# Gated quantized context product, then gated layer-norm FFN, with residual adds

A Trainium2 kernel in raw Bass, and a series of changes to it. Each change is traced through the code, then its result is given.

The kernel works on eight row tiles (`MT`) and four 512-column chunks (`NC`) per batch, and each context chunk arrives as eight granules (`NG`). Context granules are scaled on scalar, rounded on vector and centered into `A2`; the first 24 are centered by vector and raise `a2_first`, the later ones by scalar and raise `a2_ready`. Normalised, quantized row tiles are transposed by sync into `A1T`; PE multiplies them with `A2` into four PSUM banks `Y`, and vector's `take1` adds the result to `X`, while column and row sums correct for the zero points. A second layer norm is split into two fp16 halves and multiplied with `KW`, whose bytes serve before that as staging space `far`. Semaphore counts alone order the five queues, so each wait must be met by work that does not stand behind it.

## The inputs

The reference program's inputs, by name, type and shape:

~~~text
x: float32 [2, 1024, 2048]
ctx_4096: float32 [2, 2048, 2048]
g_xattn: float32 [1]
g_ffn: float32 [1]
L0_xattn_x1_scale: float32 [1]
L0_xattn_x1_zp: float32 [1]
L0_xattn_x2_scale: float32 [1]
L0_xattn_x2_zp: float32 [1]
L0_ffn_kernel: bool [2048, 2048]
L0_ffn_scale: float32 []
~~~

## The kernel

This version passes the check below.

~~~python
from contextlib import ExitStack
import concourse.bass as bass
from concourse import mybir
def gated_quant_ffn_kernel(nc, x, ctx_in, g_attn, g_ffn, x1_scale, x1_zp, x2_scale, x2_zp, kw, kw_scale, out):
    F32, BF16, F16, F8, U8 = (mybir.dt.float32, mybir.dt.bfloat16, mybir.dt.float16,
                              mybir.dt.float8e4, mybir.dt.uint8)
    ALU, ACT = mybir.AluOpType, mybir.ActivationFunctionType
    AX = mybir.AxisListType
    B, S, D = x.shape
    K = ctx_in.shape[1]
    P = 128
    MT = S // P
    KT = K // P
    W = 512
    NC = D // W
    UK = W // P
    GK = 2
    NG = KT // GK
    EXC = round(D * 0.8)
    INH = -4.0
    EPS = 1e-5
    HS = 1024.0
    MAGIC = 1.5 * 2.0 ** 23
    QMAX = 255.0
    x_t = x.rearrange("b (m p) n -> b m p n", p=P)
    out_t = out.rearrange("b (m p) n -> b m p n", p=P)
    ctx_t = ctx_in.rearrange("b (t p) n -> b p t n", p=P)
    kw_t = kw.rearrange("(t p) n -> p t n", p=P)
    st = ExitStack()
    with st:
        def sb(name, shape, dt):
            return st.enter_context(nc.sbuf_tensor(name, shape, dt))
        def pb(name, shape, dt):
            return st.enter_context(nc.psum_tensor(name, shape, dt))
        def sem(name):
            return st.enter_context(nc.semaphore(name))
        X = sb("X", [P, MT, D], F32)
        A1T = sb("A1T", [P, KT, MT, P], BF16)
        A2 = sb("A2", [P, 2, KT, W], BF16)
        KW = sb("KW", [P, KT, D], F8)
        XT = sb("XT", [P, 2, NC, 2, UK, P], F16)
        stage = sb("stage", [P, 4, GK, W], F32)
        uf = sb("uf", [P, 2, W], F32)
        a1 = sb("a1", [P, 2, W], BF16)
        xn = sb("xn", [P, W], F32)
        hl = sb("hl", [P, 2, 2, W], F16)
        uw = XT[:, :, :, :, :, :].rearrange("p a c h t q -> p (a c h t q)").bitcast(F32)\
            .rearrange("p (a n) -> p a n", n=D)
        aw = [uf[:, :, :].rearrange("p a n -> p (a n)").bitcast(BF16),
              hl[:, :, :, :].rearrange("p a h n -> p (a h n)").bitcast(BF16)]
        acc = sb("acc", [P, GK, W], F16)
        sums = [acc[:, :, :],
                xn[:, :].bitcast(F16).rearrange("p (a n) -> p a n", a=GK)]
        ones = sb("ones", [P, P], F16)
        bn = sb("bn", [P, 2, NC, 6], F32)
        mv1 = sb("mv1", [P, 2, 2], F32)
        mv2 = sb("mv2", [P, 2, 2], F32)
        w1 = sb("w1", [P, 2, 4], F32)
        w2 = sb("w2", [P, 2, 4], F32)
        rs1 = sb("rs1", [P, 2, NC], F32)
        rsum = sb("rsum", [P, 1], F32)
        beta = sb("beta", [P, MT], F32)
        par = sb("par", [P, 32], F32)
        ksc = sb("ksc", [P, 1], F32)
        gate_t = sb("gate_t", [P, 1], F32)
        pcon = sb("pcon", [P, 4], F32)
        CONSTS = 6
        Y = [pb(f"Y{i}", [P, W], F32) for i in range(4)]
        corr = pb("corr", [P, NC, W], F32)
        kw_u8 = KW[:, :, :].bitcast(U8)
        KH = KT // 2
        far = KW[:, :, :].rearrange("p t n -> p (t n)").bitcast(F32)\
            .rearrange("p (s a n) -> p s a n", a=GK, n=W)
        NEAR, FAR = 4, 8
        ROUND = NEAR + FAR
        def in_far(g):
            return isinstance(g, int) and g < 2 * ROUND and g % ROUND >= NEAR
        def staged(g):
            return far[:, g % ROUND - NEAR] if in_far(g) else stage[:, g % NEAR]
        (S1, S2, Z1, Z2, GA, GF, KS, R1, R2, C1, C2, D1, D2, N1, N2, TA, TF, AL, AD1, AD2, AK,
         AF) = range(22)
        def pc(i):
            return par[:, i:i + 1]
        scale_in = sem("scale_in")
        gain_in = sem("gain_in")
        x_first = [sem(f"x_first{m}") for m in range(MT)]
        x_next = [sem(f"x_next{i}") for i in range(2)]
        ctx_arrived = [sem(f"ctx_arrived{i}") for i in range(4)]
        far_arrived = [sem(f"far_arrived{i}") for i in range(FAR)]
        kw_in = [sem(f"kw_in{i}") for i in range(2)]
        out_stored = [sem(f"out_stored{i}") for i in range(2)]
        const_ready = sem("const_ready")
        const_step = sem("const_step")
        tanh_ready = sem("tanh_ready")
        par_step = sem("par_step")
        recip_ready = sem("recip_ready")
        center_ready = sem("center_ready")
        par_ready = sem("par_ready")
        kw_ready = sem("kw_ready")
        c_scaled = sem("c_scaled")
        c_rounded = sem("c_rounded")
        a2_first = sem("a2_first")
        a2_ready = sem("a2_ready")
        first_sums = sem("first_sums")
        acc_ready = sem("acc_ready")
        acc_zeroed = sem("acc_zeroed")
        corr_raw = sem("corr_raw")
        corr_ready = sem("corr_ready")
        bn1_parts = sem("bn1_parts")
        var1_ready = sem("var1_ready")
        w1_ready = sem("w1_ready")
        u_scaled = sem("u_scaled")
        u_rounded = sem("u_rounded")
        a1_ready = sem("a1_ready")
        a1_turned = [sem(f"a1_turned{i}") for i in range(2)]
        rsum_ready = sem("rsum_ready")
        beta_ready = sem("beta_ready")
        bn2_parts = sem("bn2_parts")
        var2_ready = sem("var2_ready")
        w2_ready = sem("w2_ready")
        hi_ready = sem("hi_ready")
        xn_ready = sem("xn_ready")
        lo_ready = sem("lo_ready")
        xt_turned = [sem(f"xt_turned{i}") for i in range(2)]
        y_ready = sem("y_ready")
        pre_ready = sem("pre_ready")
        y_taken = sem("y_taken")
        pool_step = sem("pool_step")
        block = st.enter_context(nc.Block())
        half = MT // 2
        first_groups = [(0, 0), (0, 1), (1, 0), (0, 2), (1, 1), (1, 2), (0, 3), (1, 3), (0, 4), (0, 5), (0, 6),
                        (0, 7), (1, 4), (1, 5), (1, 6), (1, 7)]
        def g1(b, c, m):
            if b == 0 and c < 2:
                return first_groups.index((c, m))
            return b * 2 * MT * NC + c * MT + m
        def g2(b, m, q):
            return (2 * b + 1) * MT * NC + NC * m + q
        def a2_users_done(C):
            b, c = divmod(C, NC)
            return g1(b, c, MT - 1) + 1
        def units(L, q=0):
            return L if isinstance(L, int) and L < MT else L * NC + (q - MT * (NC - 1))
        WARM = {(0, 1): 75, (1, 0): 40}
        def a2(n):
            return (a2_first, n) if isinstance(n, int) and n <= 3 * NG else (a2_ready, n - 3 * NG)
        def a1_turns(L, q=0):
            if isinstance(L, int) and L < MT:
                return 16 * (L // 2)
            return L * (8 * NC) + (16 * (q // 2) - 8 * NC * MT + 8 * MT)
        def xt_turns(b, T, q):
            return T * (8 * NC) + (8 * NC * MT * b + 16 * (q // 2))
        PRE_SPANS = [{2: (0, 3), 3: (3, 4)}, {1: (0, 2), 2: (2, 3), 3: (3, 4)}]
        PRES = [MT * len(spans) for spans in PRE_SPANS]
        LO, HI = 2, MT - 2
        def kw_factor(t):
            return 1.0 if (t + 1) * P <= EXC else INH if t * P >= EXC else ksc[:, :]
        def slots(eng, slot):
            for m in range(LO):
                slot(m, m)
            with eng.Fori(0, (HI - LO) // 2) as i:
                m = i * 2 + LO
                slot(m, LO)
                slot(m + 1, LO + 1)
            for m in range(HI, MT):
                slot(m, m)
        @block.sync
        def _(sp):
            def load_x(m):
                sp.dma_start(X[:, m, :], x_t[0, m]).then_inc(x_first[m], 16)
            def load_ctx(g, j=None):
                C, jj = divmod(g, NG)
                b, c = divmod(C, NC)
                if g >= ROUND:
                    sp.wait_ge(*a2(g - NEAR + 1 if g >= 2 * ROUND + NEAR else g - ROUND + 1))
                arrived = far_arrived[g % ROUND - NEAR] if in_far(g) else ctx_arrived[g % NEAR]
                sp.dma_start(staged(g), ctx_t[b, :, jj * GK:(jj + 1) * GK, c * W:(c + 1) * W])\
                    .then_inc(arrived, 16)
            def load_kw(h):
                sp.wait_ge(*a2(2 * ROUND))
                sp.dma_start(kw_u8[:, h * KH:(h + 1) * KH, :], kw_t[:, h * KH:(h + 1) * KH, :])\
                    .then_inc(kw_in[h], 16)
            def turn_tile(L):
                sp.wait_ge(a1_ready, units(L) + 1)
                sp.dma_start_transpose(A1T[:, :, L, :], aw[L % 2]).then_inc(a1_turned[L % 2], 16)
            def turn_a1(L, m, q):
                sp.wait_ge(a1_ready, units(L, q) + 1)
                sp.dma_start_transpose(A1T[:, q * UK:(q + 1) * UK, m, :], a1[:, q % 2])\
                    .then_inc(a1_turned[q % 2], 16)
            def turn_hl(b, T, q, p):
                if q == 0 and (not isinstance(T, int) or b or T >= 2):
                    sp.wait_ge(y_ready, T * NC + (g2(b, 0, 0) - NC) if not isinstance(T, int) or T >= 2
                               else g2(b - 1, MT - 2 + T, NC - 1) + 1)
                sp.wait_ge(lo_ready, T * NC + (b * MT * NC + q + 1))
                sp.dma_start_transpose(XT[:, p, q].rearrange("p h t c -> p (h t) c"),
                                       hl[:, q % 2].rearrange("p h n -> p (h n)"))\
                    .then_inc(xt_turned[q % 2], 16)
            load_x(0)
            sp.wait_ge(scale_in, 16 * 4)
            load_x(1)
            for i, t in ((GA, g_attn), (GF, g_ffn), (KS, kw_scale)):
                sp.dma_start(pc(i), t.rearrange("(a b) -> a b", a=1).broadcast_to([P, 1])).then_inc(gain_in, 16)
            for g in range(4, 8):
                load_ctx(g)
            turn_tile(0)
            load_ctx(8)
            load_ctx(9)
            load_x(2)
            load_ctx(10)
            load_ctx(11)
            turn_tile(1)
            load_ctx(12)
            load_ctx(13)
            load_x(3)
            load_ctx(14)
            load_ctx(15)
            turn_tile(2)
            load_x(4)
            load_x(5)
            turn_tile(3)
            load_x(6)
            load_x(7)
            turn_tile(4)
            load_ctx(16)
            load_ctx(17)
            for L in (5, 6, 7):
                turn_tile(L)
                load_ctx(2 * L + 8)
                load_ctx(2 * L + 9)
            for g in range(24, 28):
                load_ctx(g)
            load_kw(0)
            for g in range(28, 32):
                load_ctx(g)
            load_kw(1)
            for g in range(32, 36):
                load_ctx(g)
            for q in range(NC):
                turn_hl(0, 0, q, 0)
            def store_out(b, m, par_):
                sp.wait_ge(y_taken, g2(b, m, NC - 1) + 1)
                sp.dma_start(out_t[b, m], X[:, m, :]).then_inc(out_stored[par_], 16)
            def stored(b, m, p):
                return 16 * (b * half) + 8 * (m - p + 2)
            def load_next(m, p):
                sp.wait_ge(out_stored[p], stored(0, m, p))
                sp.dma_start(X[:, m, :], x_t[1, m]).then_inc(x_next[p], 16)
            def turn_steps(b, m, s, q):
                if s < MT - 1:
                    if q == 0:
                        turn_hl(b, m + 1, 0, (s + 1) % 2)
                    if q < NC - 1:
                        turn_hl(b, m + 1, q + 1, (s + 1) % 2)
            def slot0(m, s):
                for q in range(NC):
                    turn_steps(0, m, s, q)
                    if s < LO:
                        load_ctx(4 * NG + NC * (s + 1) + q)
                    elif s < HI and q < 2:
                        load_ctx(5 * NG + NC + 2 * (s - LO) + q)
                    if s >= 1 and q == 0:
                        store_out(0, m - 1, (s - 1) % 2)
                    if s >= 1 and q == 1:
                        load_next(m - 1, (s - 1) % 2)
                    if s >= 2:
                        turn_a1(m + (MT - 2), m - 2, q)
            for m in range(MT):
                slot0(m, m)
            store_out(0, MT - 1, 1)
            turn_a1(2 * MT - 2, MT - 2, 0)
            turn_a1(2 * MT - 2, MT - 2, 1)
            load_next(MT - 1, 1)
            turn_a1(2 * MT - 2, MT - 2, 2)
            turn_a1(2 * MT - 2, MT - 2, 3)
            for q in range(NC):
                turn_a1(2 * MT - 1, MT - 1, q)
            for g in range(6 * NG + 4, 8 * NG):
                load_ctx(g)
            for q in range(NC):
                turn_hl(1, 0, q, 0)
            def slot1(m, s):
                for q in range(NC):
                    turn_steps(1, m, s, q)
                    if s >= 1 and q == 0:
                        p = (s - 1) % 2
                        sp.wait_ge(out_stored[p], stored(1, m - 3, p))
                        store_out(1, m - 1, p)
            for m in range(MT):
                slot1(m, m)
            sp.wait_ge(out_stored[1], stored(1, MT - 3, 1))
            for q, cols in ((NC - 2, slice(0, D - W)), (NC - 1, slice(D - W, D))):
                sp.wait_ge(y_taken, g2(1, MT - 1, q) + 1)
                sp.dma_start(out_t[1, MT - 1, :, cols], X[:, MT - 1, cols]).then_inc(out_stored[1], 16)
            sp.wait_ge(out_stored[0], 16 * MT)
            sp.wait_ge(out_stored[1], 16 * (MT + 1))
        @block.gpsimd
        def _(pool):
            nc.gpsimd.memset(ones[:, :], 1.0).then_inc(const_ready, 1)
            for i, v in enumerate((EPS, -0.5, HS, -HS)):
                nc.gpsimd.memset(pcon[:, i:i + 1], v).then_inc(const_ready, 1)
            nc.gpsimd.memset(ksc[:, :], 1.0).then_inc(const_step, 1)
            pool.wait_ge(const_step, 1)
            nc.gpsimd.affine_select(out=ksc[:, :], in_=ksc[:, :], compare_op=ALU.is_ge, fill=INH,
                                    base=EXC % P - 1, pattern=[[0, 1]], channel_multiplier=-1)\
                .then_inc(const_ready, 1)
            pool.wait_ge(const_ready, CONSTS)
            pool.wait_ge(recip_ready, 1)
            gt = nc.gpsimd.tensor_tensor
            def rstd1(L, p):
                pool.wait_ge(var1_ready, L + 1)
                if not isinstance(L, int) or L:
                    pool.wait_ge(w1_ready, L)
                w = w1[:, p]
                gt(w[:, 0:1], mv1[:, p, 1:2], pcon[:, 0:1], ALU.add).then_inc(pool_step, 1)
                yield
                gt(w[:, 1:2], w[:, 0:1], pcon[:, 1:2], ALU.pow).then_inc(pool_step, 1)
                yield
                if not isinstance(L, int) or L >= 2:
                    pool.wait_ge(u_scaled, units(L - 2, 3 if not isinstance(L, int) or L >= MT + 2 else 0) + 1)
                gt(w[:, 2:3], w[:, 1:2], pc(R1), ALU.mult).then_inc(pool_step, 1)
                yield
                gt(w[:, 0:1], w[:, 2:3], mv1[:, p, 0:1], ALU.mult).then_inc(pool_step, 1)
                yield
                gt(w[:, 3:4], pc(Z1), w[:, 0:1], ALU.subtract).then_inc(w1_ready, 1)
            def rstd2(T, p):
                pool.wait_ge(var2_ready, T + 1)
                if not isinstance(T, int) or T:
                    pool.wait_ge(w2_ready, T)
                w = w2[:, p]
                gt(w[:, 0:1], mv2[:, p, 1:2], pcon[:, 0:1], ALU.add).then_inc(pool_step, 1)
                yield
                gt(w[:, 1:2], w[:, 0:1], pcon[:, 1:2], ALU.pow).then_inc(pool_step, 1)
                yield
                if not isinstance(T, int) or T >= 2:
                    pool.wait_ge(hi_ready, T * NC - NC)
                    pool.wait_ge(lo_ready, T * NC - NC)
                gt(w[:, 2:3], w[:, 1:2], pcon[:, 2:3], ALU.mult).then_inc(pool_step, 1)
                yield
                gt(w[:, 0:1], w[:, 1:2], pcon[:, 3:4], ALU.mult).then_inc(pool_step, 1)
                yield
                gt(w[:, 3:4], w[:, 0:1], mv2[:, p, 0:1], ALU.mult).then_inc(w2_ready, 1)
            def run(base, gen, n0):
                k = n0
                for _ in gen:
                    k += 1
                    pool.wait_ge(pool_step, base + k)
            def summed(*js):
                for c, j in js:
                    if j == 1:
                        if c >= 2:
                            pool.wait_ge(corr_raw, c - 1)
                    else:
                        pool.wait_ge(first_sums, c * (NG - 1) + j - 1)
                    pool.wait_ge(*a2(c * NG + j + 1))
                    left = sums[c % 2] if j > 1 else A2[:, c % 2, 0:GK, :]
                    gt(sums[c % 2], left, A2[:, c % 2, j * GK:(j + 1) * GK, :], ALU.add).then_inc(first_sums, 1)
            todo = [(c, j) for c in range(NC) for j in range(1, NG)]
            run(0, rstd1(0, 0), 0)
            ahead, done = (0, 2, 4, 3, 2, 0, 1, 1), 0
            for L in range(1, MT):
                summed(*todo[done:done + ahead[L]])
                done += ahead[L]
                run(4 * L, rstd1(L, L % 2), 0)
            summed(*todo[done:])
            for T in range(2):
                run(4 * (MT + T), rstd2(T, T), 0)
            at = 4 * (MT + 2)
            def slot0(m, s):
                base = m * 8 + (at if s == 0 else at - 4 - 4 * (s - HI if s > HI else 0))
                if s < HI:
                    run(base, rstd2(m + 2, s % 2), 0)
                if s >= 1:
                    run(base, rstd1(m + (MT - 1), (s - 1) % 2), 4 if s < HI else 0)
            slots(nc.gpsimd, slot0)
            at += 4 * (HI + MT - 1)
            run(at, rstd1(2 * MT - 1, 1), 0)
            at += 4
            for T in range(2):
                run(at + 4 * T, rstd2(MT + T, T), 0)
            at += 8
            with nc.gpsimd.Fori(0, HI // 2) as i:
                for p in range(2):
                    run(i * 8 + at, rstd2(i * 2 + (MT + 2 + p), p), 4 * p)
        @block.scalar
        def _(act):
            for i, t in ((S1, x1_scale), (S2, x2_scale), (Z1, x1_zp), (Z2, x2_zp)):
                act.dma_start(pc(i), t.rearrange("(a b) -> a b", a=1).broadcast_to([P, 1])).then_inc(scale_in, 16)
            for g in range(4):
                act.dma_start(stage[:, g], ctx_t[0, :, g * GK:(g + 1) * GK, 0:W]).then_inc(ctx_arrived[g], 16)
            act.wait_ge(scale_in, 16 * 4)
            act.wait_ge(recip_ready, 1)
            def ctx_scale(g, s):
                if in_far(g):
                    act.wait_ge(far_arrived[g % ROUND - NEAR], 16 * (g // ROUND + 1))
                    src = staged(g)
                else:
                    act.wait_ge(ctx_arrived[s], 16 * (g // ROUND + 1) if isinstance(g, int) and g < 2 * ROUND
                                else (g - s) * 4 + (16 - 4 * 2 * FAR))
                    src = stage[:, s]
                nc.scalar.activation(src, src, ACT.Relu, bias=pc(Z2), scale=pc(R2)).then_inc(c_scaled, 1)
            def ctx_center(g, s, slot, j):
                act.wait_ge(c_rounded, g + 1)
                nc.scalar.activation(A2[:, slot, bass.ds(j * GK, GK), :], stage[:, s], ACT.Identity,
                                     bias=pc(N2)).then_inc(a2_ready, 1)
            def a2_free(C):
                if C >= 2:
                    act.wait_ge(y_ready, a2_users_done(C - 2))
                    if C - 2 < NC:
                        act.wait_ge(first_sums, (NG - 1) * (C - 1))
                    else:
                        act.wait_ge(acc_ready, NG * (C - 1 - NC))
            def scale(*gs):
                for g in gs:
                    ctx_scale(g, g % 4)
            def center(*gs):
                for g in gs:
                    C, j = divmod(g, NG)
                    if j == 0:
                        a2_free(C)
                    ctx_center(g, g % 4, C % 2, j)
            def quantized(C):
                g = C * NG
                center(*range(g, g + 4))
                scale(*range(g + 4, g + 8))
                center(*range(g + 4, g + 8))
            def tile_scale(L):
                act.wait_ge(w1_ready, L + 1)
                if L >= 2:
                    act.wait_ge(a1_ready, L - 1)
                nc.scalar.activation(uw[:, L % 2], X[:, L, :], ACT.Relu, bias=w1[:, L % 2, 3:4],
                                     scale=w1[:, L % 2, 2:3]).then_inc(u_scaled, 1)
            def tile_center(L):
                act.wait_ge(u_rounded, L + 1)
                if L >= 2:
                    act.wait_ge(a1_turned[L % 2], a1_turns(L))
                    act.wait_ge(beta_ready, L - 1)
                nc.scalar.activation(aw[L % 2], uw[:, L % 2], ACT.Identity, bias=pc(N1),
                                     accum_out=rs1[:, L % 2, 0:1]).then_inc(a1_ready, 1)
            def u_scale(L, q, p, m):
                if q == 0:
                    act.wait_ge(w1_ready, L + 1)
                act.wait_ge(a1_ready, units(L, q) - 1 if q >= 2 or not isinstance(L, int) or L > MT else MT)
                nc.scalar.activation(uf[:, q % 2], X[:, m, q * W:(q + 1) * W], ACT.Relu,
                                     bias=w1[:, p, 3:4], scale=w1[:, p, 2:3]).then_inc(u_scaled, 1)
            def u_center(L, q, p):
                act.wait_ge(u_rounded, units(L, q) + 1)
                act.wait_ge(a1_turned[q % 2], a1_turns(L, q))
                if q == 0:
                    act.wait_ge(beta_ready, L - 1)
                nc.scalar.activation(a1[:, q % 2], uf[:, q % 2], ACT.Identity, bias=pc(N1),
                                     accum_out=rs1[:, p, q:q + 1]).then_inc(a1_ready, 1)
            def ln1_tile(L):
                m, p = L % MT, L % 2
                u_scale(L, 0, p, m)
                for q in range(1, NC):
                    u_scale(L, q, p, m)
                    u_center(L, q - 1, p)
                u_center(L, NC - 1, p)
            def hi(b, T, q, p):
                if q == 0:
                    act.wait_ge(w2_ready, T + (b * MT + 1))
                if not isinstance(T, int) or b or T or q >= 2:
                    act.wait_ge(xt_turned[q % 2], xt_turns(b, T, q))
                nc.scalar.activation(hl[:, q % 2, 0], X[:, T, q * W:(q + 1) * W], ACT.Identity,
                                     bias=w2[:, p, 3:4], scale=w2[:, p, 2:3]).then_inc(hi_ready, 1)
            def convert_kw(*tiles):
                for t in tiles:
                    act.wait_ge(kw_in[t // KH], 16)
                    nc.scalar.activation(KW[:, t, :], kw_u8[:, t, :], ACT.Copy, scale=kw_factor(t),
                                         saturate=False).then_inc(kw_ready, 1)
            scale(0, 1, 2, 3)
            tile_scale(0)
            scale(4)
            act.wait_ge(gain_in, 16 * 3)
            nc.scalar.activation(par[:, TA:TF + 1], par[:, GA:GF + 1], ACT.Tanh).then_inc(tanh_ready, 1)
            act.wait_ge(center_ready, 1)
            tile_center(0)
            scale(5, 6, 7)
            tile_scale(1)
            scale(8, 9)
            tile_center(1)
            scale(10, 11)
            tile_scale(2)
            scale(12, 13)
            tile_center(2)
            scale(14, 15)
            tile_scale(3)
            tile_center(3)
            tile_scale(4)
            for L in range(4, MT):
                if L + 1 < MT:
                    tile_scale(L + 1)
                tile_center(L)
            scale(*range(16, 28))
            quantized(3)
            convert_kw(*range(0, KT - 4))
            for q in range(NC):
                hi(0, 0, q, 0)
                convert_kw(KT - 4 + q)
            hi(0, 1, 0, 1)
            def split_steps(b, m, s, q):
                if q < NC - 1:
                    if s < MT - 1:
                        hi(b, m + 1, q + 1, (s + 1) % 2)
                elif s < MT - 2:
                    hi(b, m + 2, 0, s % 2)
            def slot0(m, s):
                for q in range(NC):
                    split_steps(0, m, s, q)
                    if s >= 2:
                        u_scale(m + (MT - 2), q, s % 2, m - 2)
                    if s < LO:
                        scale(4 * NG + NC * s + q)
                        center(4 * NG + NC * s + q)
                        if s == LO - 1 and q == NC - 1:
                            a2_free(NC + 1)
                    elif s < HI and q in (1, 2):
                        j = (m - LO) * 2 + (q - 1)
                        sg = (5 * NG + 2 * (s - LO) + q - 1) % 4
                        ctx_scale(j + 5 * NG, sg)
                        ctx_center(j + 5 * NG, sg, 1, j)
                    if s >= 2:
                        u_center(m + (MT - 2), q, s % 2)
            slots(nc.scalar, slot0)
            scale(*range(6 * NG, 6 * NG + 4))
            ln1_tile(2 * MT - 2)
            ln1_tile(2 * MT - 1)
            quantized(6)
            scale(*range(7 * NG, 7 * NG + 4))
            quantized(7)
            for q in range(NC):
                hi(1, 0, q, 0)
            hi(1, 1, 0, 1)
            def slot1(m, s):
                for q in range(NC):
                    split_steps(1, m, s, q)
            slots(nc.scalar, slot1)
        @block.tensor
        def _(pe):
            pe.wait_ge(const_ready, CONSTS)
            def product1(b, c, m):
                C, y, L = b * NC + c, g1(b, c, m), b * MT + m
                if m:
                    pe.wait_ge(*a2(NG * (C + 1)))
                if b == 0:
                    pe.wait_ge(a1_turned[m % 2], a1_turns(m) + 16)
                else:
                    for q in (NC - 2, NC - 1):
                        pe.wait_ge(a1_turned[q % 2], a1_turns(L, q) + 16)
                if y >= 4:
                    pe.wait_ge(y_taken, y - 3)
                for t in range(KT):
                    if m == 0 and t % GK == 0:
                        pe.wait_ge(*a2(NG * C + t // GK + 1))
                    last = nc.tensor.matmul(Y[y % 4][:, :], A1T[:, t, m, :], A2[:, C % 2, t, :],
                                            start=(t == 0), stop=(t == KT - 1))
                last.then_inc(y_ready, 1)
            def column_sums(C):
                if C >= NC:
                    pe.wait_ge(pre_ready, PRES[0])
                    pe.wait_ge(acc_ready, NG * (C + 1 - NC))
                else:
                    pe.wait_ge(first_sums, (NG - 1) * (C + 1))
                for t in range(GK):
                    src = acc[:, t, :] if C >= NC else sums[C % 2][:, t]
                    last = nc.tensor.matmul(corr[:, C % NC, :], ones[:, :], src,
                                            start=(t == 0), stop=(t == GK - 1))
                last.then_inc(corr_raw, 1)
            def product2(b, m, q, p):
                for t in range(KT):
                    if isinstance(m, int) and m == 0 and q == 0 and t % UK == 0:
                        u = t // UK
                        pe.wait_ge(xt_turned[u % 2], xt_turns(b, m, u) + 16)
                    for h in range(2):
                        last = nc.tensor.matmul(Y[q % 4][:, :], XT[:, p, t // UK, h, t % UK, :],
                                                KW[:, t, q * W:(q + 1) * W],
                                                start=(t == 0 and h == 0), stop=(t == KT - 1 and h == 1))
                last.then_inc(y_ready, 1)
            def keep_warm(n):
                for _ in range(n):
                    nc.tensor.matmul(corr[:, NC - 1, 0:P], ones[:, :], ones[:, :], start=True, stop=True)
            pe.wait_ge(*a2(4))
            keep_warm(110)
            for c, m in first_groups:
                if (c, m) in WARM:
                    keep_warm(WARM[c, m])
                product1(0, c, m)
                if (c, m) in ((1, half - 1), (1, half)):
                    column_sums(0 if m < half else 1)
            for b in range(B):
                for c in range(2 if b == 0 else 0, NC):
                    for m in range(MT):
                        product1(b, c, m)
                        if m == 0 and b * NC + c > NC:
                            column_sums(b * NC + c)
                        if m == 0 and b == 0:
                            column_sums(c)
                def slot(m, s):
                    for q in range(NC):
                        pe.wait_ge(y_taken, m * NC + (g2(b, 0, q) - 3))
                        if q == 0 and s == 0:
                            if b == 0:
                                pe.wait_ge(kw_ready, KT)
                        elif q == 0:
                            for i in (NC - 2, NC - 1):
                                pe.wait_ge(xt_turned[i % 2], xt_turns(b, m, i) + 16)
                        if not isinstance(m, int):
                            nc.tensor.matmul(corr[:, NC - 1, 0:1], ones[:, :], ones[:, 0:1], start=True, stop=True)
                        product2(b, m, q, s % 2)
                    if b == 0 and s == LO - 1:
                        column_sums(NC)
                slots(nc.tensor, slot)
        @block.vector
        def _(dve):
            n = [0]
            def step(ins):
                n[0] += 1
                ins.then_inc(par_step, 1)
                dve.wait_ge(par_step, n[0])
            ts, tt = nc.vector.tensor_scalar, nc.vector.tensor_tensor
            dve.wait_ge(scale_in, 16 * 4)
            nc.vector.reciprocal(par[:, R1:R2 + 1], par[:, S1:S2 + 1]).then_inc(recip_ready, 1)
            def centers():
                z, c, d, ng = (par[:, i:i + 2] for i in (Z1, C1, D1, N1))
                step(ts(c, z, 0.0, QMAX, ALU.max, ALU.min))
                step(ts(c, c, MAGIC, None, ALU.add))
                step(ts(ng, c, -1.0, None, ALU.mult))
                step(ts(c, c, -MAGIC, None, ALU.add))
                tt(d, c, z, ALU.subtract).then_inc(center_ready, 1)
            def gains():
                dve.wait_ge(center_ready, 1)
                dve.wait_ge(gain_in, 16 * 3)
                dve.wait_ge(tanh_ready, 1)
                step(ts(pc(AL), pc(TA), pc(S1), pc(S2), ALU.mult, ALU.mult))
                step(ts(par[:, AD1:AD2 + 1], par[:, D1:D2 + 1], pc(AL), None, ALU.mult))
                ts(pc(AK), pc(AD1), pc(D2), float(K), ALU.mult, ALU.mult).then_inc(par_ready, 1)
                ts(pc(AF), pc(TF), pc(KS), 1.0 / HS, ALU.mult, ALU.mult).then_inc(par_ready, 1)
                dve.wait_ge(par_ready, 2)
            def gate(t):
                nc.vector.memset(t, 0.0)
            def stats(src, k, mv, parts, count, var_ready):
                if not isinstance(count, int) or count > 1:
                    dve.wait_ge(var_ready, count - 1)
                gate(mv)
                for q in range(NC):
                    last = nc.vector.bn_stats(bn[:, k, q], src[:, q * W:(q + 1) * W])
                last.then_inc(parts, 1)
                dve.wait_ge(parts, count)
                gate(gate_t[:, :])
                nc.vector.bn_aggr(mv, bn[:, k]).then_inc(var_ready, 1)
            def stats1(L, m, p, first=None):
                if first is not None:
                    dve.wait_ge(x_first[first], 16)
                else:
                    dve.wait_ge(x_next[p], (m - p) * 8 + 16)
                if not isinstance(L, int) or L >= 2:
                    dve.wait_ge(w1_ready, L - 1)
                stats(X[:, m], 0, mv1[:, p], bn1_parts, L + 1, var1_ready)
            def stats2(b, T, p):
                if isinstance(T, int):
                    dve.wait_ge(y_taken, g1(b, NC - 1, T) + 1)
                if not isinstance(T, int) or b or T >= 2:
                    dve.wait_ge(w2_ready, T + (b * MT - 1))
                    dve.wait_ge(lo_ready, T * NC + (b * MT - 1) * NC)
                stats(X[:, T], 1, mv2[:, p], bn2_parts, T + (b * MT + 1), var2_ready)
            def u_round(L, q):
                dve.wait_ge(u_scaled, units(L, q) + 1)
                ts(uf[:, q % 2], uf[:, q % 2], QMAX, MAGIC, ALU.min, ALU.add).then_inc(u_rounded, 1)
            def row_beta(L, m, p):
                if isinstance(L, int) and L < MT:
                    dve.wait_ge(a1_ready, L + 1)
                    src = rs1[:, p, 0:1]
                else:
                    dve.wait_ge(a1_ready, units(L, NC - 1) + 1)
                    dve.wait_ge(beta_ready, L)
                    nc.vector.reduce_sum(rsum[:, :], rs1[:, p], axis=AX.X).then_inc(rsum_ready, 1)
                    dve.wait_ge(rsum_ready, L - (MT - 1))
                    src = rsum[:, :]
                ts(beta[:, bass.ds(m, 1)], src, pc(AD2), pc(AK), ALU.mult, ALU.add).then_inc(beta_ready, 1)
            def tile_round(L):
                dve.wait_ge(u_scaled, L + 1)
                ts(uw[:, L % 2], uw[:, L % 2], QMAX, MAGIC, ALU.min, ALU.add).then_inc(u_rounded, 1)
            def ctx_round(g, s):
                dve.wait_ge(c_scaled, g + 1)
                src = staged(g) if isinstance(g, int) else stage[:, s]
                ts(src, src, QMAX, MAGIC, ALU.min, ALU.add).then_inc(c_rounded, 1)
            def rounded(*gs):
                for g in gs:
                    ctx_round(g, g % 4)
            def centered(*gs):
                for g in gs:
                    C, j = divmod(g, NG)
                    if j == 0 and C == 2:
                        dve.wait_ge(y_ready, a2_users_done(0))
                        dve.wait_ge(first_sums, NG - 1)
                    dve.wait_ge(c_rounded, g + 1)
                    ts(A2[:, C % 2, j * GK:(j + 1) * GK, :], staged(g), pc(N2), None, ALU.add)\
                        .then_inc(a2_first, 1)
            def acc_zero(C):
                dve.wait_ge(corr_raw, C)
                nc.vector.memset(acc[:, :, :], 0.0).then_inc(acc_zeroed, 1)
                dve.wait_ge(acc_zeroed, C + 1 - NC)
            def ctx_sum(g, slot, j):
                dve.wait_ge(*a2(g + 1))
                if not isinstance(g, int) or g > NC * NG:
                    dve.wait_ge(acc_ready, g - NC * NG)
                tt(acc[:, :, :], acc[:, :, :], A2[:, slot, bass.ds(j * GK, GK), :], ALU.add)\
                    .then_inc(acc_ready, 1)
            def summed(*gs):
                for g in gs:
                    ctx_sum(g, g // NG % 2, g % NG)
            def ctx_granule(g):
                C, j = divmod(g, NG)
                if j == 0:
                    acc_zero(C)
                ctx_round(g, g % 4)
                if j:
                    summed(g - 1)
                if j == NG - 1:
                    summed(g)
            def scale_corr(C):
                dve.wait_ge(corr_raw, C + 1)
                cc = corr[:, C % NC, :]
                ts(cc, cc, pc(AD1), None, ALU.mult).then_inc(corr_ready, 1)
            def pre(b, c, m):
                first, end = PRE_SPANS[b][c]
                dve.wait_ge(corr_ready, b * NC + end)
                dve.wait_ge(beta_ready, b * MT + m + 1)
                if first < c:
                    dve.wait_ge(y_taken, g1(b, c - 1, m) + 1)
                xs = X[:, m, first * W:end * W]
                cs = corr[:, first:end, :].rearrange("p c n -> p (c n)")
                nc.vector.scalar_tensor_tensor(xs, xs, beta[:, m:m + 1], cs, ALU.add, ALU.add)\
                    .then_inc(pre_ready, 1)
            def take1(b, c, m):
                y = g1(b, c, m)
                if c in PRE_SPANS[b]:
                    dve.wait_ge(pre_ready, b * PRES[0] + MT * sorted(PRE_SPANS[b]).index(c) + m + 1)
                dve.wait_ge(y_ready, y + 1)
                xs = X[:, m, c * W:(c + 1) * W]
                nc.vector.scalar_tensor_tensor(xs, Y[y % 4][:, :], pc(AL), xs, ALU.mult, ALU.add)\
                    .then_inc(y_taken, 1)
            def take2(b, m, q):
                dve.wait_ge(y_ready, m * NC + (g2(b, 0, q) + 1))
                xs = X[:, m, q * W:(q + 1) * W]
                nc.vector.scalar_tensor_tensor(xs, Y[q % 4][:, :], pc(AF), xs, ALU.mult, ALU.add)\
                    .then_inc(y_taken, 1)
            def lo(b, T, q, p):
                tu = T * NC + (b * MT * NC + q)
                if q == 0:
                    dve.wait_ge(w2_ready, T + (b * MT + 1))
                if not isinstance(T, int) or b or T or q:
                    dve.wait_ge(lo_ready, tu)
                ts(xn[:, :], X[:, T, q * W:(q + 1) * W], mv2[:, p, 0:1], w2[:, p, 2:3],
                   ALU.subtract, ALU.mult).then_inc(xn_ready, 1)
                dve.wait_ge(xn_ready, tu + 1)
                dve.wait_ge(hi_ready, tu + 1)
                tt(hl[:, q % 2, 1], xn[:, :], hl[:, q % 2, 0], ALU.subtract).then_inc(lo_ready, 1)
            def groups(b, c, ms, beside=lambda m: None):
                ms = list(ms)
                if c in PRE_SPANS[b]:
                    pre(b, c, ms[0])
                for m, after in zip(ms, ms[1:] + [None]):
                    beside(m)
                    if after is not None and c in PRE_SPANS[b]:
                        pre(b, c, after)
                    take1(b, c, m)
            def beside_chunk(C, sums, ahead):
                g = C * NG
                rounds = {2: [g + 4], 3: [g + 5, g + 6], 4: [g + 7]}
                if ahead:
                    rounds.update({6: [g + 8, g + 9], 7: [g + 10, g + 11]})
                adds = {1: [g, g + 1], 2: [g + 2], 3: [g + 3], 4: [g + 4], 5: [g + 5], 6: [g + 6], 7: [g + 7]}
                def beside(m):
                    if sums and m == 0:
                        acc_zero(C)
                    rounded(*rounds.get(m, ()))
                    if sums:
                        summed(*adds.get(m, ()))
                return beside
            def stats_of(L):
                stats1(L, L, L % 2, first=L)
            stats_of(0)
            centers()
            def both(*gs):
                for g in gs:
                    rounded(g)
                    centered(g)
            both(0, 1, 2, 3)
            tile_round(0)
            stats_of(1)
            both(4, 5, 6, 7)
            tile_round(1)
            both(8, 9)
            gains()
            for L in range(2):
                row_beta(L, L, L)
            stats_of(2)
            both(10, 11)
            tile_round(2)
            both(12, 13)
            stats_of(3)
            row_beta(2, 2, 0)
            both(14, 15)
            taken = {3: 2, 4: 2, 5: 2, 6: 1, 7: 1}
            done = 0
            for L in range(3, MT):
                tile_round(L)
                if L == 3:
                    stats_of(4)
                if L + 2 < MT:
                    stats_of(L + 2)
                if L > 3:
                    row_beta(L - 1, L - 1, (L - 1) % 2)
                for c, m in first_groups[done:done + taken[L]]:
                    take1(0, c, m)
                done += taken[L]
            row_beta(7, 7, 1)
            for i, (c, m) in enumerate(first_groups[done:first_groups.index((1, half))]):
                take1(0, c, m)
                rounded(16 + 2 * i, 17 + 2 * i)
            plan = {half: ([24, 25], [16, 17, 18, 19]), half + 1: ([26, 27], [20, 21, 22, 23])}
            def third_chunk(m):
                if m in plan:
                    centered(*plan[m][1])
                    rounded(*plan[m][0])
            groups(0, 1, range(half, MT), third_chunk)
            for c in range(3):
                scale_corr(c)
            groups(0, 2, range(MT), beside_chunk(3, sums=False, ahead=False))
            def last_chunk(b):
                scale_corr(b * NC + NC - 1)
                def split(m):
                    if 0 < m <= 2:
                        stats2(b, m - 1, m - 1)
                    if m >= MT - NC:
                        lo(b, 0, m - (MT - NC), 0)
                groups(b, NC - 1, range(MT), split)
                lo(b, 1, 0, 1)
            last_chunk(0)
            def split_steps(b, m, s, q):
                if s < MT - 2 and q == 2:
                    stats2(b, m + 2, s % 2)
                if q < NC - 1:
                    if s < MT - 1:
                        lo(b, m + 1, q + 1, (s + 1) % 2)
                elif s < MT - 2:
                    lo(b, m + 2, 0, s % 2)
                if q:
                    take2(b, m, q - 1)
                elif s:
                    take2(b, m - 1, NC - 1)
            def slot0(m, s):
                for q in range(NC):
                    split_steps(0, m, s, q)
                    if s < LO:
                        ctx_granule(4 * NG + NC * s + q)
                    elif s < HI and q in (1, 2):
                        j = (m - LO) * 2 + (q - 1)
                        sg = (5 * NG + 2 * (s - LO) + q - 1) % 4
                        ctx_round(j + 5 * NG, sg)
                        ctx_sum(j + 5 * NG, 1, j)
                    if s >= 2:
                        u_round(m + (MT - 2), q)
                    if q == NC - 1 and s >= 1:
                        stats1(m + (MT - 1), m - 1, (s - 1) % 2)
                if s == LO - 1:
                    acc_zero(NC + 1)
                if s >= 2:
                    row_beta(m + (MT - 2), m - 2, s % 2)
            slots(nc.vector, slot0)
            take2(0, MT - 1, NC - 1)
            for q in range(NC):
                u_round(2 * MT - 2, q)
            row_beta(2 * MT - 2, MT - 2, 0)
            groups(1, 0, range(2))
            stats1(2 * MT - 1, MT - 1, 1)
            groups(1, 0, [2])
            for q in range(NC):
                u_round(2 * MT - 1, q)
            row_beta(2 * MT - 1, MT - 1, 1)
            groups(1, 0, range(3, MT), lambda m: rounded(6 * NG + m - NC) if m >= NC else None)
            scale_corr(NC)
            scale_corr(NC + 1)
            groups(1, 1, range(MT), beside_chunk(6, sums=True, ahead=True))
            scale_corr(NC + 2)
            groups(1, 2, range(MT), beside_chunk(7, sums=True, ahead=False))
            last_chunk(1)
            def slot1(m, s):
                for q in range(NC):
                    split_steps(1, m, s, q)
            slots(nc.vector, slot1)
            take2(1, MT - 1, NC - 1)
_INS = ["x", "ctx_4096", "g_xattn", "g_ffn", "L0_xattn_x1_scale", "L0_xattn_x1_zp", "L0_xattn_x2_scale",
        "L0_xattn_x2_zp", "L0_ffn_kernel", "L0_ffn_scale"]
def kernel(**inputs):
    import numpy as np
    import concourse.bacc as bacc
    from concourse.bass_utils import run_bass_kernel_spmd
    nc = bacc.Bacc("TRN2", target_bir_lowering=False, num_devices=1)
    arrays, args = {}, []
    for name in _INS:
        a = np.ascontiguousarray(inputs[name])
        if a.ndim == 0:
            a = a.reshape(1)
        arrays[f"in_{name}"] = a
        args.append(nc.dram_tensor(f"in_{name}", a.shape, mybir.dt.from_np(a.dtype), kind="ExternalInput").ap())
    shape = arrays["in_x"].shape
    out = nc.dram_tensor("out", shape, mybir.dt.float32, kind="ExternalOutput").ap()
    gated_quant_ffn_kernel(nc, *args, out)
    r = run_bass_kernel_spmd(nc, [arrays], core_ids=[0])
    return r.results[0]["out"]
~~~

## The check

Each version is built for the chip and then run in the instruction-level simulator with its race detector on. The run must end, and the outputs must be finite and agree with the reference within bounds. A version can fail by a data race (a PSUM bank conflict among them), a semaphore race, a deadlock, NaN or inf, wrong values, a read of memory that it has not written, or a refusal by the build. The simulator fills memory that was never written with NaN and refuses most reads of bytes that still belong to an earlier tile.

## Change 1, to the kernel above

This one passes the check and is taken as given; some later changes start from it.

~~~diff
--- before.py
+++ after.py
@@ -141,7 +141,7 @@
             return g1(b, c, MT - 1) + 1
         def units(L, q=0):
             return L if isinstance(L, int) and L < MT else L * NC + (q - MT * (NC - 1))
-        WARM = {(0, 1): 75, (1, 0): 40}
+        WARM = {(0, 1): 110, (1, 0): 40}
         def a2(n):
             return (a2_first, n) if isinstance(n, int) and n <= 3 * NG else (a2_ready, n - 3 * NG)
         def a1_turns(L, q=0):
@@ -593,7 +593,7 @@
                         product1(b, c, m)
                         if m == 0 and b * NC + c > NC:
                             column_sums(b * NC + c)
-                        if m == 0 and b == 0:
+                        if m == 4 - c and b == 0:
                             column_sums(c)
                 def slot(m, s):
                     for q in range(NC):
@@ -802,8 +802,10 @@
             stats_of(3)
             row_beta(2, 2, 0)
             both(14, 15)
-            taken = {3: 2, 4: 2, 5: 2, 6: 1, 7: 1}
-            done = 0
+            take1(0, 0, 0)
+            take1(0, 0, 1)
+            taken = {3: 1, 4: 2, 5: 2, 6: 1, 7: 0}
+            done = 2
             for L in range(3, MT):
                 tile_round(L)
                 if L == 3:
~~~

## Change 2, to the kernel above

~~~diff
--- before.py
+++ after.py
@@ -177,7 +177,7 @@
                 sp.dma_start(staged(g), ctx_t[b, :, jj * GK:(jj + 1) * GK, c * W:(c + 1) * W])\
                     .then_inc(arrived, 16)
             def load_kw(h):
-                sp.wait_ge(*a2(2 * ROUND))
+                sp.wait_ge(a2_ready, NEAR + FAR)
                 sp.dma_start(kw_u8[:, h * KH:(h + 1) * KH, :], kw_t[:, h * KH:(h + 1) * KH, :])\
                     .then_inc(kw_in[h], 16)
             def turn_tile(L):
@@ -214,8 +214,8 @@
             load_x(3)
             load_ctx(14)
             load_ctx(15)
+            load_x(4)
             turn_tile(2)
-            load_x(4)
             load_x(5)
             turn_tile(3)
             load_x(6)
~~~

The change makes `load_kw` wait for `a2_ready` at `NEAR + FAR` instead of `a2_first` at 24, and issues `load_x(4)` before `turn_tile(2)`. Two things are to be checked: whether every read of `far` has finished before `load_kw` overwrites `KW`, and whether `a2_ready` reaches `NEAR + FAR` from granules that sync loads before `load_kw(0)`.

`far` is a view of `KW` and holds granules 4 to 11 and 16 to 23, last read by vector's `centered`. Twelve counts of `a2_ready` stand for granules 24 to 35. Granule 32 first passes `a2_free(4)`, which waits for `y_ready` at 24, and `product1(0, 2, 1)` waits for `a2_first` at 24 before that. Every read of `far` has then ended, so the overwrite would be safe.

`a2_ready` is raised only in `ctx_center`, from granule 24 on. Scalar loads granules 0 to 3; sync issues 4 to 27 before `load_kw(0)` and 28 to 31 behind it. `quantized(3)` centers 24 to 27, which gives 4 counts, and then `scale(28)` waits for `ctx_arrived[0]` at 28 * 4 + 16 - 64 = 64. Granules 0, 12 and 24 have brought it to 48.

The circle is closed. Sync waits in `load_kw(0)` for 12 and has 4; the fifth count needs `scale(28)`; that needs `load_ctx(28)`, which stands behind `load_kw(0)` on sync. Vector then stops in its rounding of granule 28, and PE runs out of taken `Y` banks.

Verdict: it deadlocks.

Result: the version deadlocked.

~~~text
DeadlockException: Deadlock detected!
simulate(): machine quiescent with 51 timeline(s) still parked — deadlock:
  core 0 I-1102: parked on SemWait { wait: SyncWait { sync_type: semaphore, id: 112, ant_name: Some("ctx_arrived0"), wait_mode: sem_ge_imm, wait_value: Some(64), wait_reg: None }, receive_overhead_ns: 8 }
  core 0 I-1104: parked on DeviceAcquire { device: Engine { engine: Activation, component: WAIT_STAGE }, role: OTHER, parts: DeviceParts { mask: 65535, mode: 0 } }
  core 0 I-1106: parked on DeviceAcquire { device: Engine { engine: Activation, component: WAIT_STAGE }, role: OTHER, parts: DeviceParts { mask: 65535, mode: 0 } }
  core 0 I-1108: parked on DeviceAcquire { device: Engine { engine: Activation, component: WAIT_STAGE }, role: OTHER, parts: DeviceParts { mask: 65535, mode: 0 } }
[cut]
~~~

## Change 3, on top of change 1

~~~diff
--- before.py
+++ after.py
@@ -219,21 +219,16 @@
             load_x(5)
             turn_tile(3)
             load_x(6)
+            turn_tile(4)
             load_x(7)
-            turn_tile(4)
-            load_ctx(16)
-            load_ctx(17)
-            for L in (5, 6, 7):
-                turn_tile(L)
-                load_ctx(2 * L + 8)
-                load_ctx(2 * L + 9)
-            for g in range(24, 28):
+            for g in range(16, 20):
                 load_ctx(g)
+            turn_tile(5)
             load_kw(0)
-            for g in range(28, 32):
-                load_ctx(g)
+            turn_tile(6)
             load_kw(1)
-            for g in range(32, 36):
+            turn_tile(7)
+            for g in range(20, 4 * NG + 4):
                 load_ctx(g)
             for q in range(NC):
                 turn_hl(0, 0, q, 0)
@@ -351,7 +346,7 @@
                             pool.wait_ge(corr_raw, c - 1)
                     else:
                         pool.wait_ge(first_sums, c * (NG - 1) + j - 1)
-                    pool.wait_ge(*a2(c * NG + j + 1))
+                    pool.wait_ge(a2_ready, c * NG + j + 1)
                     left = sums[c % 2] if j > 1 else A2[:, c % 2, 0:GK, :]
                     gt(sums[c % 2], left, A2[:, c % 2, j * GK:(j + 1) * GK, :], ALU.add).then_inc(first_sums, 1)
             todo = [(c, j) for c in range(NC) for j in range(1, NG)]
@@ -593,7 +588,7 @@
                         product1(b, c, m)
                         if m == 0 and b * NC + c > NC:
                             column_sums(b * NC + c)
-                        if m == 4 - c and b == 0:
+                        if b == 0 and m == 3 - c:
                             column_sums(c)
                 def slot(m, s):
                     for q in range(NC):
~~~

The change reorders sync's context loads, `load_kw` calls and tile turns, makes the pool's `summed` wait on `a2_ready`, and moves two `column_sums` calls one group earlier. Two things are to be checked: whether `load_kw(0)`'s count of 24 on `a2_first` is reached from granules loaded before it, and whether `a2_ready` at `c * NG + j + 1` stands for the granule that `summed` reads.

`load_kw(0)` waits for `a2_first` at 24. Scalar loads granules 0 to 3, sync now issues only 4 to 19 before it, and `for g in range(20, 4 * NG + 4):` stands behind it, so at most 20 counts could come. This wait can never be met, but sync must first pass `turn_tile(1)`.

`a2_ready` is raised only in `ctx_center`, whose first granule is 24 in `quantized(3)`; granules 0 to 23 raise `a2_first`. Its count n therefore stands for granule 23 + n, not for granule n - 1. Pool's first `summed` step, `(0, 1)`, waits for `a2_ready` at 2, and it stands before `rstd1(1, 1)`, the second raise of `w1_ready`.

Scalar reaches `tile_scale(1)`, which waits for `w1_ready` at 2, long before `quantized(3)`. So pool waits for scalar's granule 25, scalar waits for pool's `rstd1(1, 1)`, and each step stands behind the other's wait. `tile_center(1)` never comes, `a1_ready` stays at 1, and sync parks in `turn_tile(1)`, ahead of `load_kw(0)`. The `column_sums` moves are never reached; all queues stop.

Verdict: it deadlocks.

Result: the version deadlocked.

~~~text
DeadlockException: Deadlock detected!
simulate(): machine quiescent with 53 timeline(s) still parked — deadlock:
  core 0 I-1006: parked on SemWait { wait: SyncWait { sync_type: semaphore, id: 147, ant_name: Some("w1_ready"), wait_mode: sem_ge_imm, wait_value: Some(2), wait_reg: None }, receive_overhead_ns: 8 }
  core 0 I-1008: parked on DeviceAcquire { device: Engine { engine: Activation, component: WAIT_STAGE }, role: OTHER, parts: DeviceParts { mask: 65535, mode: 0 } }
  core 0 I-1010: parked on DeviceAcquire { device: Engine { engine: Activation, component: WAIT_STAGE }, role: OTHER, parts: DeviceParts { mask: 65535, mode: 0 } }
  core 0 I-1012: parked on DeviceAcquire { device: Engine { engine: Activation, component: WAIT_STAGE }, role: OTHER, parts: DeviceParts { mask: 65535, mode: 0 } }
[cut]
~~~

## Change 4, on top of change 1

~~~diff
--- before.py
+++ after.py
@@ -484,16 +484,14 @@
             scale(12, 13)
             tile_center(2)
             scale(14, 15)
-            tile_scale(3)
-            tile_center(3)
-            tile_scale(4)
-            for L in range(4, MT):
-                if L + 1 < MT:
-                    tile_scale(L + 1)
+            for L in range(3, MT):
+                tile_scale(L)
                 tile_center(L)
-            scale(*range(16, 28))
+            scale(16, 17, 18, 19)
+            scale(*range(20, 28))
+            convert_kw(0, 1)
             quantized(3)
-            convert_kw(*range(0, KT - 4))
+            convert_kw(*range(2, KT - 4))
             for q in range(NC):
                 hi(0, 0, q, 0)
                 convert_kw(KT - 4 + q)
@@ -541,7 +539,7 @@
             def product1(b, c, m):
                 C, y, L = b * NC + c, g1(b, c, m), b * MT + m
                 if m:
-                    pe.wait_ge(*a2(NG * (C + 1)))
+                    pe.wait_ge(a2_ready, NG * (C + 1))
                 if b == 0:
                     pe.wait_ge(a1_turned[m % 2], a1_turns(m) + 16)
                 else:
@@ -593,7 +591,7 @@
                         product1(b, c, m)
                         if m == 0 and b * NC + c > NC:
                             column_sums(b * NC + c)
-                        if m == 4 - c and b == 0:
+                        if b == 0 and m == 3 - c:
                             column_sums(c)
                 def slot(m, s):
                     for q in range(NC):
~~~

The change runs `tile_scale` and `tile_center` strictly in turn from tile 3, converts two `KW` tiles before `quantized(3)`, makes `product1` wait on `a2_ready`, and moves two `column_sums` calls. Two things are to be checked: whether `kw_in[0]` is raised without any step scalar issues after `convert_kw(0, 1)`, and whether `a2_ready` reaches `NG * (C + 1)` when chunk `C` is in `A2`.

`convert_kw(0, 1)` waits for `kw_in[0]`, raised by `load_kw(0)` once `a2_first` is 24. Granules 16 to 23 are scaled in `scale(16, 17, 18, 19)` and `scale(*range(20, 28))`, both above it. Vector's rounding of 24 and 25, which precedes `centered` of 20, needs scales that also stand above. No later scalar step is in this chain, so taken alone the place holds.

`product1(0, 0, 1)` has `m` = 1 and now waits for `a2_ready` at 8. For chunk 0 the centering is vector's and raises `a2_first`; `a2_ready` rises only in `ctx_center`, from granule 24 on, so 8 would mean granule 31. PE has finished `product1(0, 0, 0)`, and `y_ready` is 1.

Vector has issued the early `take1(0, 0, 1)`, which waits for `y_ready` at 2, ahead of `tile_round(3)`. Scalar has run `tile_scale(3)`, and `tile_center(3)` waits for `u_rounded` at 4 with 3 counted. `quantized(3)` stands behind it. PE waits for scalar, scalar for vector, vector for PE, and none can move.

Verdict: it deadlocks.

Result: the version deadlocked.

~~~text
DeadlockException: Deadlock detected!
simulate(): machine quiescent with 7 timeline(s) still parked — deadlock:
  Core 0: ACT waits for DVE, DVE waits for PE, PE waits for ACT.
  The program has branches, so an instruction said to be still to come may never run.
  Core 0: ACT is stuck at I-1037 (EventSemaphore, just before kernel.py:437): u_rounded (Sem149) is 3 and must be >= 4. DVE I-5283 (TensorScalarPtr, kernel.py:680) would add 1, but comes 1 instruction after I-5281, where DVE is stuck; 28 more instructions would add to it.
  Core 0: DVE is stuck at I-5281 (TensorScalarPtr, kernel.py:739): y_ready (Sem163) is 1 and must be >= 2. PE I-2101 (Matmult, kernel.py:553) would add 1, but comes 16 instructions after I-2085, where PE is stuck; 110 more instructions would add to it.
[cut]
~~~

## Change 5, to the kernel above

~~~diff
--- before.py
+++ after.py
@@ -141,7 +141,6 @@
             return g1(b, c, MT - 1) + 1
         def units(L, q=0):
             return L if isinstance(L, int) and L < MT else L * NC + (q - MT * (NC - 1))
-        WARM = {(0, 1): 75, (1, 0): 40}
         def a2(n):
             return (a2_first, n) if isinstance(n, int) and n <= 3 * NG else (a2_ready, n - 3 * NG)
         def a1_turns(L, q=0):
@@ -221,14 +220,15 @@
             load_x(6)
             load_x(7)
             turn_tile(4)
-            load_ctx(16)
-            load_ctx(17)
-            for L in (5, 6, 7):
-                turn_tile(L)
-                load_ctx(2 * L + 8)
-                load_ctx(2 * L + 9)
+            for g in range(16, 20):
+                load_ctx(g)
+            turn_tile(5)
+            for g in range(20, 24):
+                load_ctx(g)
+            turn_tile(6)
             for g in range(24, 28):
                 load_ctx(g)
+            turn_tile(7)
             load_kw(0)
             for g in range(28, 32):
                 load_ctx(g)
@@ -491,7 +491,9 @@
                 if L + 1 < MT:
                     tile_scale(L + 1)
                 tile_center(L)
-            scale(*range(16, 28))
+                if L > 4:
+                    scale(2 * L + 6, 2 * L + 7)
+            scale(*range(22, 28))
             quantized(3)
             convert_kw(*range(0, KT - 4))
             for q in range(NC):
@@ -576,14 +578,7 @@
                                                 KW[:, t, q * W:(q + 1) * W],
                                                 start=(t == 0 and h == 0), stop=(t == KT - 1 and h == 1))
                 last.then_inc(y_ready, 1)
-            def keep_warm(n):
-                for _ in range(n):
-                    nc.tensor.matmul(corr[:, NC - 1, 0:P], ones[:, :], ones[:, :], start=True, stop=True)
-            pe.wait_ge(*a2(4))
-            keep_warm(110)
             for c, m in first_groups:
-                if (c, m) in WARM:
-                    keep_warm(WARM[c, m])
                 product1(0, c, m)
                 if (c, m) in ((1, half - 1), (1, half)):
                     column_sums(0 if m < half else 1)
@@ -802,7 +797,7 @@
             stats_of(3)
             row_beta(2, 2, 0)
             both(14, 15)
-            taken = {3: 2, 4: 2, 5: 2, 6: 1, 7: 1}
+            taken = {3: 2, 4: 2, 5: 2, 6: 2, 7: 1}
             done = 0
             for L in range(3, MT):
                 tile_round(L)
@@ -810,15 +805,17 @@
                     stats_of(4)
                 if L + 2 < MT:
                     stats_of(L + 2)
-                if L > 3:
-                    row_beta(L - 1, L - 1, (L - 1) % 2)
+                row_beta(L, L, L % 2)
                 for c, m in first_groups[done:done + taken[L]]:
                     take1(0, c, m)
                 done += taken[L]
-            row_beta(7, 7, 1)
-            for i, (c, m) in enumerate(first_groups[done:first_groups.index((1, half))]):
+                if L > 5:
+                    rounded(2 * L + 4, 2 * L + 5)
+            left = first_groups[done:first_groups.index((1, half))]
+            for i, (c, m) in enumerate(left):
                 take1(0, c, m)
-                rounded(16 + 2 * i, 17 + 2 * i)
+                if i < 2:
+                    rounded(20 + 2 * i, 21 + 2 * i)
             plan = {half: ([24, 25], [16, 17, 18, 19]), half + 1: ([26, 27], [20, 21, 22, 23])}
             def third_chunk(m):
                 if m in plan:
~~~

The change removes the warm-up matmuls, loads granules 16 to 27 between later tile turns, and moves some `scale`, `rounded`, `row_beta` and `take1` calls into or within the tile loops. Two things are to be checked: whether `row_beta(L)`'s wait on `a1_ready` needs only vector work issued before it, and whether granules 16 to 27 are each scaled and rounded once, in one order.

`row_beta(L, L, L % 2)` waits for `a1_ready` at `L + 1`, raised by `tile_center(L)`. That step needs `tile_round(L)`, just above in the same iteration, and `beta_ready` at `L - 1`, from `row_beta(L - 2)`. Scalar issues `tile_scale(L + 1)` before it for `L` from 4 to 6; this needs `stats_of(L + 1)`, which vector issued one iteration earlier, since `L == 3` runs tiles 4 and 5. All of vector's part stands above the wait. The moved takes `(1, 3)` and `(0, 4)` need `a2_first` at 16 or less, `y_taken` at 5 or less and the turned tiles 3 and 4; vector's part of that stands above them too.

Scalar scales 16, 17 after `tile_center(5)`, 18, 19 after `tile_center(6)`, 20, 21 after `tile_center(7)`, then 22 to 27. Sync loads 16 to 19 behind `turn_tile(4)`, 20 to 23 behind `turn_tile(5)` and 24 to 27 behind `turn_tile(6)`, each turn fed by an earlier center. Vector rounds 16, 17 at `L == 6` and 18, 19 at `L == 7`. `taken` sums to 9, so `left` has three groups, and `i < 2` gives 20 to 23; `plan` rounds 24 to 27. Each granule is scaled and rounded once, in order, so `c_scaled` and `c_rounded` name the right granules.

Verdict: it passes the check.

Result: the version passed the check.

## Change 6, to the kernel above

~~~diff
--- before.py
+++ after.py
@@ -806,24 +806,20 @@
             done = 0
             for L in range(3, MT):
                 tile_round(L)
-                if L == 3:
-                    stats_of(4)
-                if L + 2 < MT:
-                    stats_of(L + 2)
-                if L > 3:
-                    row_beta(L - 1, L - 1, (L - 1) % 2)
+                if L + 1 < MT:
+                    stats_of(L + 1)
+                row_beta(L, L, L % 2)
                 for c, m in first_groups[done:done + taken[L]]:
                     take1(0, c, m)
                 done += taken[L]
-            row_beta(7, 7, 1)
-            for i, (c, m) in enumerate(first_groups[done:first_groups.index((1, half))]):
+            rounded(16, 17, 18, 19)
+            for c, m in first_groups[done:first_groups.index((1, half))]:
                 take1(0, c, m)
-                rounded(16 + 2 * i, 17 + 2 * i)
-            plan = {half: ([24, 25], [16, 17, 18, 19]), half + 1: ([26, 27], [20, 21, 22, 23])}
+            plan = {half: ([], [16, 17, 18, 19]), half + 1: ([20, 21],) * 2, half + 2: ([22, 23],) * 2,
+                    half + 3: ([24, 25, 26, 27], [])}
             def third_chunk(m):
-                if m in plan:
-                    centered(*plan[m][1])
-                    rounded(*plan[m][0])
+                rounded(*plan[m][0])
+                centered(*plan[m][1])
             groups(0, 1, range(half, MT), third_chunk)
             for c in range(3):
                 scale_corr(c)
~~~

The change runs `stats_of` one tile ahead instead of two, calls `row_beta(L)` in its own iteration, and regroups the rounding and centering of granules 16 to 27. Two things are to be checked: whether `tile_scale(L + 1)` can get `w1_ready` before vector blocks in `row_beta(L)`, and whether `plan` rounds each granule once, in order, and centers 16 to 23 only after rounding.

`tile_scale(L + 1)` waits for `w1_ready` at `L + 2`, which pool raises after `stats_of(L + 1)`. In iteration `L` vector issues `tile_round(L)`, then `stats_of(L + 1)`, and only then `row_beta(L, L, L % 2)`. The latter waits for `tile_center(L)`, which for `L` from 4 to 6 stands behind `tile_scale(L + 1)` on scalar. Both its inputs, the statistics and the rounded tile, are above the wait, and its `beta_ready` count of `L - 1` comes from `row_beta(L - 2)`. Pool's sums in between need `a2_first` at 15 or less, and `both(14, 15)` has raised it to 16.

`rounded(16, 17, 18, 19)` precedes the four takes of `first_groups[done:first_groups.index((1, half))]`. `third_chunk` then centers 16 to 19 at group 4, rounds and centers 20, 21 at group 5 and 22, 23 at group 6, and rounds 24 to 27 at group 7. `rounded(*plan[m][0])` stands before `centered(*plan[m][1])`, so `c_rounded` at `g + 1` always covers granule `g`. `plan` has a key for each of 4 to 7, all 12 granules are rounded once in rising order, and `scale(*range(16, 28))` waits on none of it.

Verdict: it passes the check.

Result: the version passed the check.
